# Second part: expert weighting of the attention output moved to after the transpose, with routing weights spread over partitions through DRAM

A Trainium2 kernel in raw Bass, reviewed for correctness before it was run.

## The reference

~~~python
import numpy as np
import jax
import jax.numpy as jnp
def _softmax(x, axis=-1):
    return jax.nn.softmax(x, axis=axis)
def _gelu(x):
    return jax.nn.gelu(x, approximate=True)
def _silu(x):
    return jax.nn.silu(x)
def _sigmoid(x):
    return jax.nn.sigmoid(x)
def _layernorm(x, axis=-1, eps=1e-05):
    m = jnp.mean(x, axis=axis, keepdims=True)
    v = jnp.var(x, axis=axis, keepdims=True)
    return (x - m) / jnp.sqrt(v + eps)
def _scatter_add(tgt, idx, src, axis=0):
    return tgt.at[idx].add(src)
def _segment_sum(src, seg, n):
    return jax.ops.segment_sum(src, seg, n)
kernel_name = 'mk_seq_preln_d1_jaxref_r8_197ccc'
def setup_inputs(seed: int=0):
    np.random.seed(seed)
    _w = jnp.asarray
    def _L0_attn_setup():
        import jax, jax.numpy as jnp
        import numpy as np
        import math
        H = 8
        D = 32
        DEPTH = 1
        LAMBDA_INIT = 0.8 - 0.6 * math.exp(-0.3 * DEPTH)
        EPS = 1e-08
        key = jax.random.key(seed)
        ks = jax.random.split(key, 9)
        B, T, IN_DIM, OUT_DIM = (2, 256, 128, 128)
        E = 2 * H * D
        inp = {'x': jax.random.normal(ks[0], (B, T, IN_DIM), dtype=jnp.float32), 'Wq': jax.random.normal(ks[1], (IN_DIM, E), dtype=jnp.float32) * IN_DIM ** (-0.5), 'Wkv': jax.random.normal(ks[2], (IN_DIM, 2 * E), dtype=jnp.float32) * IN_DIM ** (-0.5), 'Wout': jax.random.normal(ks[3], (E, OUT_DIM), dtype=jnp.float32) * E ** (-0.5), 'lambda_q1': 0.1 * jax.random.normal(ks[4], (D,), dtype=jnp.float32), 'lambda_k1': 0.1 * jax.random.normal(ks[5], (D,), dtype=jnp.float32), 'lambda_q2': 0.1 * jax.random.normal(ks[6], (D,), dtype=jnp.float32), 'lambda_k2': 0.1 * jax.random.normal(ks[7], (D,), dtype=jnp.float32), 'gamma': jnp.ones((2 * D,), dtype=jnp.float32)}
        return inp
    _L0_attn_in = _L0_attn_setup()
    def _L0_ffn_setup():
        import jax, jax.numpy as jnp
        import numpy as np
        HIDDEN = 128
        HEAD_DIM = 64
        N_EXPERTS = 16
        MIN_EXPERTS = 2
        B, T = (4, 256)
        def _normalize(x, axis):
            n = jnp.sqrt(jnp.sum(x * x, axis=axis, keepdims=True))
            return x / jnp.maximum(n, 1e-12)
        def _ste(x):
            hard = jax.lax.stop_gradient((x > 0).astype(x.dtype))
            return hard + x - jax.lax.stop_gradient(x)
        def _gating(hidden_states, sim_matrix, gates):
            b, t, c = hidden_states.shape
            flat = hidden_states.reshape(b * t, c)
            logits = _normalize(flat, -1) @ _normalize(sim_matrix, 0) - jax.nn.sigmoid(gates)
            gated = jax.nn.relu(logits)
            mask = _ste(gated)
            inactive = jnp.sum(mask, axis=1) == 0
            _, fb_idx = jax.lax.top_k(logits, MIN_EXPERTS)
            fb = jnp.zeros_like(mask).at[jnp.arange(b * t)[:, None], fb_idx].set(1.0)
            fb_applied = inactive[:, None] & (fb > 0)
            mask = jnp.where(fb_applied, 1.0, mask)
            masked_logits = jnp.where(mask > 0, gated, -jnp.inf)
            return jax.nn.softmax(masked_logits, axis=-1).reshape(b, t, -1)
        key = jax.random.key(seed)
        ks = jax.random.split(key, 6)
        xav_qkv = float(np.sqrt(6.0 / (HIDDEN + HEAD_DIM)))
        return {'hidden_states': jax.random.normal(ks[0], (B, T, HIDDEN), dtype=jnp.float32), 'sim_matrix': jax.random.normal(ks[1], (HIDDEN, N_EXPERTS), dtype=jnp.float32), 'gates': jnp.zeros((N_EXPERTS,), dtype=jnp.float32), 'q_proj': jax.random.uniform(ks[2], (N_EXPERTS, HIDDEN, HEAD_DIM), jnp.float32, -xav_qkv, xav_qkv), 'k_proj': jax.random.uniform(ks[3], (N_EXPERTS, HIDDEN, HEAD_DIM), jnp.float32, -xav_qkv, xav_qkv), 'v_proj': jax.random.uniform(ks[4], (N_EXPERTS, HIDDEN, HEAD_DIM), jnp.float32, -xav_qkv, xav_qkv), 'o_proj': jax.random.uniform(ks[5], (N_EXPERTS, HEAD_DIM, HIDDEN), jnp.float32, -xav_qkv, xav_qkv)}
    _L0_ffn_in = _L0_ffn_setup()
    _d = {'L0_attn_x': _L0_attn_in['x'], 'L0_attn_Wq': _L0_attn_in['Wq'], 'L0_attn_Wkv': _L0_attn_in['Wkv'], 'L0_attn_Wout': _L0_attn_in['Wout'], 'L0_attn_lambda_q1': _L0_attn_in['lambda_q1'], 'L0_attn_lambda_k1': _L0_attn_in['lambda_k1'], 'L0_attn_lambda_q2': _L0_attn_in['lambda_q2'], 'L0_attn_lambda_k2': _L0_attn_in['lambda_k2'], 'L0_attn_gamma': _L0_attn_in['gamma'], 'L0_ffn_sim_matrix': _L0_ffn_in['sim_matrix'], 'L0_ffn_gates': _L0_ffn_in['gates'], 'L0_ffn_q_proj': _L0_ffn_in['q_proj'], 'L0_ffn_k_proj': _L0_ffn_in['k_proj'], 'L0_ffn_v_proj': _L0_ffn_in['v_proj'], 'L0_ffn_o_proj': _L0_ffn_in['o_proj']}
    _x0 = _d['L0_attn_x']
    _d['L0_attn_x'] = jax.random.normal(jax.random.fold_in(jax.random.key(seed), 1), (4, 1024, 128), dtype=_x0.dtype)
    del _x0
    return _d
def reference(L0_attn_x, L0_attn_Wq, L0_attn_Wkv, L0_attn_Wout, L0_attn_lambda_q1, L0_attn_lambda_k1, L0_attn_lambda_q2, L0_attn_lambda_k2, L0_attn_gamma, L0_ffn_sim_matrix, L0_ffn_gates, L0_ffn_q_proj, L0_ffn_k_proj, L0_ffn_v_proj, L0_ffn_o_proj):
    def _L0_attn_ref(x, Wq, Wkv, Wout, lambda_q1, lambda_k1, lambda_q2, lambda_k2, gamma):
        import jax, jax.numpy as jnp
        import numpy as np
        import math
        H = 8
        D = 32
        DEPTH = 1
        LAMBDA_INIT = 0.8 - 0.6 * math.exp(-0.3 * DEPTH)
        EPS = 1e-08
        B, T, _ = x.shape
        scaling = D ** (-0.5)
        q = (x @ Wq).reshape(B, T, 2 * H, D).transpose(0, 2, 1, 3) * scaling
        kv = x @ Wkv
        k, v = jnp.split(kv, 2, axis=-1)
        k = k.reshape(B, T, 2 * H, D).transpose(0, 2, 1, 3)
        v = v.reshape(B, T, H, 2 * D).transpose(0, 2, 1, 3)
        dots = jnp.einsum('bhqd,bhkd->bhqk', q, k)
        attn_w = jax.nn.softmax(dots.astype(jnp.float32), axis=-1).astype(dots.dtype)
        lam1 = jnp.exp(jnp.sum(lambda_q1 * lambda_k1))
        lam2 = jnp.exp(jnp.sum(lambda_q2 * lambda_k2))
        lam = lam1 - lam2 + LAMBDA_INIT
        attn_w = attn_w.reshape(B, H, 2, T, T)
        attn_w = attn_w[:, :, 0] - lam * attn_w[:, :, 1]
        attn = jnp.einsum('bhqk,bhkd->bhqd', attn_w, v)
        rms = jnp.sqrt(jnp.mean(attn * attn, axis=-1, keepdims=True))
        attn = gamma * (attn / (rms + EPS))
        attn = attn * (1.0 - LAMBDA_INIT)
        attn = attn.transpose(0, 2, 1, 3).reshape(B, T, 2 * H * D)
        return attn @ Wout
    def _L0_ffn_ref(hidden_states, sim_matrix, gates, q_proj, k_proj, v_proj, o_proj):
        import jax, jax.numpy as jnp
        import numpy as np
        HIDDEN = 128
        HEAD_DIM = 64
        N_EXPERTS = 16
        MIN_EXPERTS = 2
        B, T = (4, 256)
        def _normalize(x, axis):
            n = jnp.sqrt(jnp.sum(x * x, axis=axis, keepdims=True))
            return x / jnp.maximum(n, 1e-12)
        def _ste(x):
            hard = jax.lax.stop_gradient((x > 0).astype(x.dtype))
            return hard + x - jax.lax.stop_gradient(x)
        def _gating(hidden_states, sim_matrix, gates):
            b, t, c = hidden_states.shape
            flat = hidden_states.reshape(b * t, c)
            logits = _normalize(flat, -1) @ _normalize(sim_matrix, 0) - jax.nn.sigmoid(gates)
            gated = jax.nn.relu(logits)
            mask = _ste(gated)
            inactive = jnp.sum(mask, axis=1) == 0
            _, fb_idx = jax.lax.top_k(logits, MIN_EXPERTS)
            fb = jnp.zeros_like(mask).at[jnp.arange(b * t)[:, None], fb_idx].set(1.0)
            fb_applied = inactive[:, None] & (fb > 0)
            mask = jnp.where(fb_applied, 1.0, mask)
            masked_logits = jnp.where(mask > 0, gated, -jnp.inf)
            return jax.nn.softmax(masked_logits, axis=-1).reshape(b, t, -1)
        b, t, c = hidden_states.shape
        rw = _gating(hidden_states, sim_matrix, gates)
        q = jnp.einsum('bte,bted->btd', rw, jnp.einsum('btc,ecd->bted', hidden_states, q_proj))
        k = jnp.einsum('bte,bted->btd', rw, jnp.einsum('btc,ecd->bted', hidden_states, k_proj))
        v = jnp.einsum('bte,bted->btd', rw, jnp.einsum('btc,ecd->bted', hidden_states, v_proj))
        scale = 1.0 / jnp.sqrt(jnp.asarray(HEAD_DIM, dtype=q.dtype))
        scores = jnp.einsum('bqd,bkd->bqk', q, k) * scale
        causal = jnp.tril(jnp.ones((t, t), dtype=bool))
        scores = jnp.where(causal, scores, -jnp.inf)
        attn = jnp.einsum('bqk,bkd->bqd', jax.nn.softmax(scores, axis=-1), v)
        mixed = attn[:, :, None, :] * rw[..., None]
        return jnp.einsum('bted,edc->btc', mixed, o_proj)
    x = L0_attn_x
    x = x + _L0_attn_ref(_layernorm(x, axis=-1), L0_attn_Wq, L0_attn_Wkv, L0_attn_Wout, L0_attn_lambda_q1, L0_attn_lambda_k1, L0_attn_lambda_q2, L0_attn_lambda_k2, L0_attn_gamma)
    x = x + _L0_ffn_ref(_layernorm(x, axis=-1), L0_ffn_sim_matrix, L0_ffn_gates, L0_ffn_q_proj, L0_ffn_k_proj, L0_ffn_v_proj, L0_ffn_o_proj)
    return x
_drawn_inputs = setup_inputs
def setup_inputs(seed=0):
    import zlib
    import numpy as np
    out = dict(_drawn_inputs(seed))
    spreads = {'L0_attn_gamma': (1.0, 0.2), 'L0_ffn_gates': (0.0, 0.1)}
    factors = {'L0_attn_lambda_q2': 4.454, 'L0_attn_lambda_k2': 4.239}
    for name, (base, spread) in spreads.items():
        noise = np.random.default_rng([zlib.crc32(name.encode()), seed]).standard_normal(out[name].shape)
        drawn = base * np.exp(spread * noise) if base else spread * noise
        out[name] = jnp.asarray(drawn.astype(out[name].dtype))
    for name, factor in factors.items():
        out[name] = (out[name] * factor).astype(out[name].dtype)
    return out
~~~

## The kernel before

This version passed the check below.

Parts that the change does not touch are left out, as marked.

~~~python
import math
from contextlib import ExitStack
import numpy as np
import concourse.bass as bass
from concourse import mybir
F32 = mybir.dt.float32
F16 = mybir.dt.float16
BF16 = mybir.dt.bfloat16
U32 = mybir.dt.uint32
ALU = mybir.AluOpType
ACT = mybir.ActivationFunctionType
AX = mybir.AxisListType
P = 128
B, T, C = 4, 1024, 128
NT = T // P
H, D = 8, 32
DV = 2 * D
G = H // 2
STEPS = B * G
UNITS = 16
ITERS = STEPS // 2
SLOTS = 2 * UNITS
HALF = T // 2
LAMBDA_INIT = 0.8 - 0.6 * math.exp(-0.3)
QSCALE = D ** -0.5
RMS_EPS = 1e-8
LN_EPS = 1e-5
PROBS = 5
TRANS_LAG = PROBS - 1
ROOT_AFTER = 4
NORM_AFTER = 5
PV_LAG = TRANS_LAG + 8
PV_END = PV_LAG + NT - 1
COPY_LAG = PV_END
ROWS_LAG = COPY_LAG + 1
STAT_LAG = ROWS_LAG + 1
ROOT_LAG = STAT_LAG + 1
NORM_LAG = STAT_LAG + 3
COLS_LAG = NORM_LAG + 1
PROJECT_LAG = COLS_LAG + 1
TAIL_SLOTS = PROJECT_LAG + 3
PROJ_SLOTS = {3: ("v1", 0), 5: ("k0", 1), 7: ("k1", 1), 11: ("v0", 1), 13: ("q0", 2), 15: ("q1", 2)}
ACT_SCALES = (2, 6)
PARTS = ("q0", "q1", "k0", "k1", "v0", "v1")
AHEAD = ("q0", "q1", "k0", "k1", "v0")
FIRST_SLOTS = {0: ("ln", 0), 1: ("ln", 1), 2: ("ln", 2), 4: ("q0", 1), 6: ("q1", 1), 8: ("ln", 3), 9: ("ln", 4), 10: ("ln", 5)}
E, DE = 16, 64
MASKED = -1e30
GATE_LEAST = 1e-12
WSCALE = 64.0
PART2_LAG = 4
X_AHEAD = 2
X_BUFS = 4
EARLY = 3
POOL_BATCHES = (0, 1)
LN2_SLOT = SLOTS + 1
BT = EARLY * NT
RSQ_SHIFT = 2.0 ** 30
RSQ_LEAST = 2.0 ** -64
RMS_SHIFT = 2.0 ** 16
SPLIT_PRODUCTS = ((0, 0), (0, 1), (1, 0))
# ... lines 62 to 87 left out
def block_kernel(nc, x, wq, wkv, wout, lq1, lk1, lq2, lk2, gamma, sim, gates, eq, ek, ev, eo, out):
    ctx = ExitStack()
    with ctx:
        stack_of = {"memory": ctx}
        def sb(name, shape, dt=F32):
            return stack_of["memory"].enter_context(nc.sbuf_tensor(name, shape, dt))
        def ps(name, shape, dt=F32):
            return stack_of["memory"].enter_context(nc.psum_tensor(name, shape, dt))
        def sem(name):
            return ctx.enter_context(nc.semaphore(name))
# ... lines 98 to 167 left out
        kv2 = sb("kv2", [P, NT, 2 * DE])
        kv_first = sb("kv_first", [P, 2 * DE])
        qs = sb("qs", [P, 2, 3, P], F16)
        qkT = sb("qkT", [P, 3, T], F16)
        p2 = prob2[:, 2:4, :]
        p2T = sb("p2T", [P, NT, P])
        nm2 = sb("nm2", [P, 2])
        sum2 = sb("sum2", [P, 2])
        rec2 = sb("rec2", [P, 2])
        mx = prob2[:, 0:2, :].rearrange("p r (e d) -> p r e d", d=DE)
        mxT = sb("mxT", [P, 2, E // 2, P], F16)
        yo = prob1[:, 4, 0:2 * C].rearrange("p (r c) -> p r c", r=2)
        t_ps = ps("t_ps", [P, 2, 512])
        s2_ps = ps("s2_ps", [P, T])
        qkv_ps = ps("qkv_ps", [P, 512])
        qk_ps = ps("qk_ps", [P, 1024], F16)
        o2_ps = ps("o2_ps", [P, 512])
        y_ps = ps("y_ps", [P, 512])
        x_in, const_in = [sem(f"x_in{b}") for b in range(B)], sem("const_in")
# ... lines 187 to 203 left out
        experts_in = sem("experts_in")
        const2_in, iota_ok, mask_ok = sem("const2_in"), sem("iota_ok"), sem("mask_ok")
        g_top, w_scaled, w_hi, w_lo = sem("g_top"), sem("w_scaled"), sem("w_hi"), sem("w_lo")
        c2_v, c2_a, c2_p = sem("c2_v"), sem("c2_a"), sem("c2_p")
        g_sum, g_mean, g_cP, g_cV, g_sq, g_ss, g_y, g_scale, g_nP, g_nV, g_T, g_A, g_V, g_lg, g_v, g_exp, rw_ok = (
            sem("g_" + n) for n in ("sum", "mean", "centred_P", "centred_V", "sq", "ss", "y", "scale", "normed_P",
                                    "normed_V", "T", "A", "V", "lg", "v", "exp", "rw"))
        xT_in = [sem(f"p2_xT_in{n}") for n in range(X_BUFS)]
        (xs_ok, xs_hi, xs_lo, qkv_ok, hi2, lo2, kv_read, kv_first_ok, qkt_ps, qkt_ok, s2_ok, max2, exp2, pT_ps,
         pT_A, pT_V, pv2, rec2_ok, mx_ok, mT_ps, mT_hi, mT_lo, y_ok, y_done) = (sem("p2_" + n) for n in (
            "xs", "xs_hi", "xs_lo", "qkv", "hi", "lo", "kv_read", "kv_first", "qkt_ps", "qkt", "s", "max", "exp",
            "pT_ps", "pT_A", "pT_V", "pv", "rec", "mx", "mT_ps", "mT_hi", "mT_lo", "y", "y_done"))
        stored = [sem("stored0"), sem("stored1")]
        C2V = 12
        GLATE, GNORM, GEXP = 6, 13, 22
        def gate_ps(n, half):
            return (t_ps[:, half, :], s2_ps[:, half * 512:(half + 1) * 512])[n % 2]
        def act_scaled(units):
            return sum(n % 8 in ACT_SCALES for n in range(units))
        def misc_free(eng, s, it, first, last):
            kind, which = misc_fill_before(s, first, last)
            if kind in PARTS:
                read(eng, kind, 2 * it + which)
# ... lines 227 to 234 left out
        def read(eng, part, j):
            eng.wait_ge(v_ok if part[0] == "v" else low_ok[part[0]], 2 * j + int(part[1]) + 1)
        def copy_probT(eng, copy, s, n, it, bank, first, last):
            v = s - TRANS_LAG
            if (first and v < 0) or (last and v >= SLOTS):
                return
            half, u = v // 8, v % 8
            if u == 0 and not (first and half < 2):
                eng.wait_ge(pv_ok, 8 * (4 * it + half - 1))
            eng.wait_ge(trans_ok, 2 * (n - TRANS_LAG) + bank + 1)
            copy(probT[:, half % 2, 4 * bank:4 * bank + 4, u // 4, (u % 4) * P:(u % 4 + 1) * P],
                 trans_ps[:, bank, :].rearrange("p (k q) -> p k q", k=4)).then_inc(probT_ok[bank], 1)
        block = ctx.enter_context(nc.Block())
        @block.sync
        def _(sp):
            def weights(par, column0, done):
                for n, w in enumerate((wq[:, bass.ds(column0, P)], wkv[:, bass.ds(column0, P)],
                                       wkv[:, bass.ds(column0 + H * DV, P)])):
                    sp.dma_start(wg[:, par, n, :], w).then_inc(done, 16)
            sp.dma_start(simn[:, :], sim).then_inc(const2_in, 16)
            sp.dma_start(sgate[:, :], gates.rearrange("(a e) -> a e", a=1).to_broadcast([P, E])).then_inc(const2_in, 16)
            for b in range(B):
                sp.dma_start(resid[:, b * NT:(b + 1) * NT, :],
# ... lines 258 to 261 left out
            for n, v in enumerate((lq1, lk1, lq2, lk2)):
                sp.dma_start(lam_in[:, n, :], v.rearrange("(a d) -> a d", a=1).to_broadcast([P, D])).then_inc(const_in, 16)
            sp.dma_start(gcol[0:DV, :], gamma.rearrange("(d a) -> d a", a=1)).then_inc(const_in, 16)
            sp.dma_start(gcol[DV:P, :], gamma.rearrange("(d a) -> d a", a=1)).then_inc(const_in, 16)
            sp.dma_start(wo_sb[:, :, :], wout.rearrange("(g p) c -> p g c", p=P)).then_inc(const_in, 16)
            out_rows = out.rearrange("b (t p) c -> p (b t) c", p=P)
            def load_step(par, token0, column0):
                weights(par, column0, step_in[par])
                sp.dma_start(xg[:, par, :], xnT[:, bass.ds(token0, T)]).then_inc(step_in[par], 16)
            def stack_rows(kind, par, subs, done):
                dst, base, order = {"q": (qa, 0, (0, 0, 1, 1)), "k": (ka, 2, (0, 1, 0, 1))}[kind]
# ... lines 273 to 276 left out
            def stack(kind, par, j, scored=None):
                halves, tiles = 2 * (j + 1), None if scored is None else 2 * scored
                sp.wait_ge(low_ok[kind], halves)
                if scored is not None:
                    sp.wait_ge(score_ok, tiles)
                stack_rows(kind, par, range(4), stacked[kind])
            for kind in "qk":
                sp.wait_ge(low_ok[kind], 2)
                stack_rows(kind, 0, (0, 1), first_stacked)
            for kind in "qk":
                stack_rows(kind, 0, (2, 3), stacked[kind])
            for par in range(2):
                sp.dma_start(xg[:, par, :], xnT[:, 0:T]).then_inc(step_in[par], 16)
            stack("q", 1, 1)
            def two_steps(it, first, last):
                for k in range(2):
                    j = 2 * it + k
                    if not last:
                        token0, column0 = (j + 2) // G * T, (j + 2) % G * P
                        sp.wait_ge(filled["v1"], j + 1)
                        load_step(k, token0, column0)
                    if not (last and k == 1):
# ... lines 299 to 301 left out
            two_steps(0, True, False)
            sp.wait_ge(ln_late, 6)
            for it in range(1, ITERS - 1):
                two_steps(it, False, False)
            two_steps(ITERS - 1, False, True)
            sp.wait_ge(resid_ok, 2 * STEPS)
            for n, w in enumerate((eq, ek, ev)):
                sp.dma_start(ew[:, :, n * DE:(n + 1) * DE], w.rearrange("e c d -> c e d")).then_inc(experts_in, 16)
            for half in range(2):
                sp.dma_start(eow[half * DE:(half + 1) * DE, :, :],
                             eo.rearrange("(g two) d c -> two d g c", two=2)[half]).then_inc(experts_in, 16)
            def transpose_x(tile):
                r, buf = tile % 2, tile % X_BUFS
                if tile >= X_BUFS:
                    sp.wait_ge(qkv_ok, tile - X_BUFS + 1)
                for part, ready in enumerate((xs_hi, xs_lo)):
                    sp.wait_ge(ready, tile + 1)
                    sp.dma_start_transpose(xsT[:, buf, part, :, :],
                                           xs_split[:, r, part, :, :].rearrange("p e c -> p (e c)")).then_inc(xT_in[buf], 16)
            def store(tile):
                sp.wait_ge(y_done, tile + 1)
                sp.dma_start(out_rows[:, tile:tile + 1, :], yo[:, tile % 2:tile % 2 + 1, :]).then_inc(stored[tile % 2], 16)
            for tile in range(B * NT + X_AHEAD + PART2_LAG):
                if tile < B * NT:
                    transpose_x(tile)
                if tile >= X_AHEAD + PART2_LAG:
                    store(tile - X_AHEAD - PART2_LAG)
            for r in range(2):
                sp.wait_ge(stored[r], 16 * B * NT // 2)
        @block.gpsimd
        def _(pool):
            pool.memset(ident[:, :], 0.0).then_inc(ident_ok, 1)
            pool.wait_ge(ident_ok, 1)
            pool.affine_select(out=ident[:, :], in_=ident[:, :], compare_op=ALU.not_equal, fill=1.0, base=0,
                               pattern=[[-1, P]], channel_multiplier=1).then_inc(ident_ok, 1)
# ... lines 337 to 347 left out
            for i in (identb, identh):
                pool.affine_select(out=i[:, :], in_=i[:, :], compare_op=ALU.not_equal, fill=1.0, base=0,
                                   pattern=[[-1, P]], channel_multiplier=1).then_inc(mask_ok, 1)
            def tokens(ap):
                return ap.unsqueeze(2).to_broadcast([P, NT, C])
            def tiles(ap):
                return ap.rearrange("p (t c) -> p t c", t=NT)
            pool.wait_ge(ln_mean, 1)
# ... lines 356 to 363 left out
            def mix(n, u):
                if n % 8 in ACT_SCALES:
                    pool.wait_ge(scaled_A, act_scaled(n + 1))
                else:
                    pool.wait_ge(c_ok, n + 1)
                    pool.tensor_scalar(prob2[:, n % 4, :], prob2[:, n % 4, :], ccol[:, u:u + 1], 1.0, ALU.mult, ALU.mult).then_inc(scaled_P, 1)
                    pool.wait_ge(scaled_P, n + 1 - act_scaled(n + 1))
                pool.tensor_tensor(prob1[:, n % PROBS, :], prob1[:, n % PROBS, :], prob2[:, n % 4, :], ALU.add).then_inc(mix_ok, 1)
            def root(h):
                ms, y, t, u, eps = (tl[:, k, :] for k in (0, 2, 3, 4, 5))
# ... lines 374 to 433 left out
        def _(pe):
# ... lines 435 to 560 left out
            for n in range(B):
                pe.wait_ge(*((g_nP, n + 1) if n in POOL_BATCHES else (g_nV, n - 1)))
                if n >= 2:
                    pe.wait_ge(g_V, 2 * (n - 1))
                for t in range(NT):
                    mm = pe.transpose(gate_ps(n, t // 4)[:, t % 4 * P:(t % 4 + 1) * P], x2n[:, n * NT + t, :], ident[:, :])
                    if t % 4 == 3:
                        mm.then_inc(g_T, 1)
                if n:
                    gate_logits(n - 1)
            gate_logits(B - 1)
            pe.wait_ge(w_lo, 2)
            pe.wait_ge(rw_ok, 1)
            pe.wait_ge(g_V, 2 * B)
            def tiles2(it, first, last):
                for t in range(NT + PART2_LAG if last else NT):
                    m = NT * it + t
                    def live(lag):
                        return not (first and t < lag) and not (last and t - lag >= NT)
                    def bank_read(bank, before):
                        pT = (pT_A, pT_V)[bank]
                        for what in before:
                            if what == "p" and live(2):
                                return pe.wait_ge(pT, m - 1)
                            if what == "y of m - 1" and live(4):
                                return pe.wait_ge(mT_lo, 2 * (m - 4) + bank + 1)
                    def experts(group):
                        if not live(0):
                            return
                        if group == 0:
                            pe.wait_ge(xT_in[t % X_BUFS], 32 * (NT // X_BUFS * it + t // X_BUFS + 1))
                        if group == 0 and not (first and t == 0):
                            pe.wait_ge(hi2, 2 * m)
                            pe.wait_ge(lo2, 2 * m)
                            pe.wait_ge(kv_read, m)
# ... lines 596 to 600 left out
                            mm.then_inc(qkv_ok, 1)
                    def p_transposes(bank):
                        v = (t - 2) % NT
                        if not live(2):
                            return
                        if bank == 0:
                            pe.wait_ge(exp2, m - 1)
                        if 4 * bank > v:
                            return
                        bank_read(bank, ("y of m - 1",))
                        for kb in range(4 * bank, min(v, 4 * bank + 3) + 1):
                            mm = pe.transpose(t_ps[:, bank, kb % 4 * P:(kb % 4 + 1) * P],
                                              p2[:, v % 2, kb * P:(kb + 1) * P], ident[:, :])
                        mm.then_inc(pT_ps, 2 if v < 4 else 1)
                    def m_transposes(bank):
                        if not live(3):
                            return
                        v = (t - 3) % NT
                        if bank == 0:
                            pe.wait_ge(mx_ok, m - 2)
                        bank_read(bank, ("p", "y of m - 1"))
                        for g in range(4):
                            e = 8 * bank + 2 * g
                            mm = pe.transpose(t_ps[:, bank, g * P:(g + 1) * P],
                                              mx[:, v % 2, e:e + 2, :].rearrange("p e d -> p (e d)"), ident[:, :])
                        mm.then_inc(mT_ps, 1)
                    if live(4):
                        pe.wait_ge(mT_lo, 2 * (m - 3))
                        if not (first and t == 4):
                            pe.wait_ge(y_done, m - 4)
                        for g in range(8):
                            for n, (x_part, w_part) in enumerate(SPLIT_PRODUCTS):
                                mm = pe.matmul(y_ps[:, 0:C], mxT[:, x_part, g, :], eow_split[:, w_part, g, :],
                                               start=g == 0 and n == 0, stop=g == 7 and n == 2)
                        mm.then_inc(y_ok, 1)
                    if live(1):
                        v = (t - 1) % NT
                        pe.wait_ge(hi2, 2 * m)
                        pe.wait_ge(lo2, 2 * m)
# ... lines 640 to 660 left out
                        mm.then_inc(s2_ok, 1)
                    experts(1)
                    if live(2):
                        v = (t - 2) % NT
                        pe.wait_ge(pT_A, m - 1)
                        pe.wait_ge(pT_V, m - 1)
                        pe.wait_ge(kv_read, m - 1)
                        pe.wait_ge(kv_first_ok, it + 1 if t >= 2 else it)
                        if not (first and t == 2):
                            pe.wait_ge(mx_ok, m - 2)
                        for kb in range(v + 1):
                            mm = pe.matmul(o2_ps[:, 0:2 * DE], p2T[:, kb, :], kv2[:, kb, :], start=kb == 0, stop=kb == v)
                        mm.then_inc(pv2, 1)
                    m_transposes(0)
                    m_transposes(1)
                    experts(2)
                    experts(3)
            tiles2(0, True, False)
            for it in range(1, B - 1):
                tiles2(it, False, False)
            tiles2(B - 1, False, True)
        @block.scalar
        def _(act):
            def act_copy(dst, src):
                return act.activation(dst, src, ACT.Copy)
            act.preload_act_table_set("natural_log_exp_and_others")
            def rsqrt_seed(y, l, v, ready, n, done_sem, k):
                act.wait_ge(ready, n)
                act.activation(l, v, ACT.Ln).then_inc(done_sem, 1)
                act.wait_ge(done_sem, k + 1)
                act.activation(y, l, ACT.Exp, scale=-0.5).then_inc(done_sem, 1)
            act.wait_ge(const2_in, 16 * 2)
            act.activation(small[:, 6, :], sgate[:, :], ACT.Exp, scale=-1.0).then_inc(c2_a, 1)
            rsqrt_seed(small[:, 3, :], small[:, 2, :], small[:, 1, :], c2_v, 2, c2_a, 1)
            act.wait_ge(ln_v, 3)
# ... lines 696 to 698 left out
            act.wait_ge(ln_y, 1)
            act.activation(stat[:, 4, 0:NT], stat[:, 3, 0:NT], ACT.Exp, scale=-0.5).then_inc(ln_y, 1)
            act.wait_ge(ln_T, 1)
            act.activation(xnT[:, 0:HALF], trans_ps[:, 0, :], ACT.Copy).then_inc(ln_A, 1)
            def proj_copy(part, j, par, wait_old, src):
                act.wait_ge(filled[part], j + 1)
                kind, half = part[0], int(part[1])
                if kind != "v":
# ... lines 707 to 710 left out
                    act.activation(split[:, 2 * "qk".index(kind), half * HALF:(half + 1) * HALF], src,
                                   ACT.Copy, scale=QSCALE if kind == "q" else 1.0).then_inc(high_ok[kind], 1)
                else:
                    act.activation(v_sb[:, par, half * 4:(half + 1) * 4, :],
                                   src.rearrange("p (t d) -> p t d", t=4), ACT.Copy).then_inc(v_ok, 1)
            for n, part in enumerate(AHEAD):
                proj_copy(part, 0, 0, None, ahead_ps[n])
# ... lines 718 to 724 left out
            act.wait_ge(ln_y, 3)
            act.activation(stat[:, 4, NT:], stat[:, 3, NT:], ACT.Exp, scale=-0.5).then_inc(ln_y, 1)
            def ln2_squares(b):
                act.wait_ge(*((g_cP, b + 1) if b in POOL_BATCHES else (g_cV, b - 1)))
                if b == 0:
                    act.wait_ge(trans_ok, 2 * STEPS * UNITS)
                act.activation(x2sq[:, b, :], x2c[:, b * NT:(b + 1) * NT, :].rearrange("p t c -> p (t c)"),
                               ACT.Square).then_inc(g_sq, 1)
            def slots(it, first, last):
                end = SLOTS - 8 + TAIL_SLOTS if last else SLOTS
                for s in range(end):
# ... lines 736 to 755 left out
                    elif fill and fill[0] == "rows":
# ... lines 757 to 759 left out
                        act.activation(attn_sq[:, :, :, :].rearrange("p t h d -> p (t h d)"), misc_ps[:, :],
                                       ACT.Square, scale=DV ** -0.5).then_inc(attn_copied, 1)
                    elif fill and fill[0] == "cols":
                        act.wait_ge(cols_ok, 4 * it + fill[1] + 1)
                        act.activation(attn_nT[:, :, :].rearrange("p t q -> p (t q)"), misc_ps[:, :],
                                       ACT.Copy).then_inc(attn_nT_ok, 1)
                    copy_probT(act, act_copy, s, n, it, 0, first, last)
                    if n >= 2 and s <= SLOTS + 1 and (n - 2) % 8 in ACT_SCALES:
                        act.wait_ge(c_ok, n - 1)
                        r = (n - 2) % PROBS
                        act.activation(prob2[:, (n - 2) % 4, :], prob2[:, (n - 2) % 4, :], ACT.Copy, scale=ccol[:, r:r + 1]).then_inc(scaled_A, 1)
                    half = half_at(s, ROOT_LAG, first, last)
                    if half is not None:
                        h = 4 * it + half
                        act.activation(tl[:, 5, :], sums[:, half % 4, 0, :], ACT.Copy, scale=RMS_EPS).then_inc(root_A, 1)
                        act.wait_ge(stat_ok, h + 1)
                        if first and half == 0:
                            act.wait_ge(rms_least_ok, 1)
                        act.activation(tl[:, 1, :], tl[:, 0, :], ACT.Ln, bias=rms_least[:, :], scale=RMS_SHIFT).then_inc(root_A, 1)
                        act.wait_ge(root_A, 3 * h + 2)
                        act.activation(tl[:, 2, :], tl[:, 1, :], ACT.Exp, scale=-0.5).then_inc(root_A, 1)
                    if s < SLOTS:
                        softmax(1)
                    half = half_at(s, COPY_LAG, first, last)
                    if half is not None:
                        act.wait_ge(pv_ok, 8 * (4 * it + half + 1))
                        if not (first and half == 0):
                            act.wait_ge(out_ok, 4 * it + half)
                        act.activation(attnT[:, :], attn_ps[:, :], ACT.Copy).then_inc(attnT_ok, 1)
                    if last and s - LN2_SLOT - 3 in range(EARLY):
                        ln2_squares(s - LN2_SLOT - 3)
# ... lines 791 to 796 left out
            def empty_gate(n):
                if n >= 2:
                    act.wait_ge(g_lg, n - 1)
                for half in range(2):
                    act.wait_ge(g_T, 2 * n + half + 1)
                    act.activation(x2T[:, n % 2, 0, half * HALF:(half + 1) * HALF], gate_ps(n, half), ACT.Copy).then_inc(g_A, 1)
            empty_gate(0)
            empty_gate(1)
# ... lines 805 to 810 left out
            for w in (ew, eow):
                act.activation(w[:, :, :], w[:, :, :], ACT.Copy, scale=WSCALE).then_inc(w_scaled, 1)
            for n, (w, split_w) in enumerate(((ew, ew_split), (eow, eow_split))):
                act.wait_ge(w_scaled, n + 1)
                act.activation(split_w[:, 0, :, :], w[:, :, :], ACT.Copy).then_inc(w_hi, 1)
            act.wait_ge(g_v, GEXP)
            act.activation(gl[:, 8, :, :], gl[:, 7, :, :], ACT.Exp).then_inc(g_exp, 1)
            def x_high(m, r):
                act.wait_ge(xs_ok, m + 1)
                act.activation(xs_split[:, r, 0, :, :], xs[:, r, :, :], ACT.Copy).then_inc(xs_hi, 1)
            for m in range(X_AHEAD):
                x_high(m, m % 2)
            def tiles2(it, first, last):
                for t in range(NT + PART2_LAG if last else NT):
                    m = NT * it + t
                    def live(lag):
                        return not (first and t < lag) and not (last and t - lag >= NT)
                    if not (last and t + X_AHEAD >= NT):
                        act.wait_ge(xT_in[t % X_BUFS], 32 * (NT // X_BUFS * it + t // X_BUFS + 1))
                        x_high(m + X_AHEAD, t % 2)
                    if live(1):
                        v = (t - 1) % NT
# ... lines 833 to 835 left out
                        act.activation(qkT[:, :, v * P:(v + 1) * P], qk_ps[:, 0:3 * P].rearrange("p (n q) -> p n q", n=3),
                                       ACT.Copy).then_inc(qkt_ok, 1)
                    if live(2):
                        v = (t - 2) % NT
                        act.wait_ge(pT_ps, 2 * (m - 2) + 1)
                        if not (first and t == 2):
                            act.wait_ge(pv2, m - 2)
                        blocks = min(v + 1, 4)
                        act.activation(p2T[:, 0:blocks, :], t_ps[:, 0, 0:blocks * P].rearrange("p (k q) -> p k q", k=blocks),
                                       ACT.Copy).then_inc(pT_A, 1)
                    if live(1):
                        v = (t - 1) % NT
                        keys = (v + 1) * P
                        act.wait_ge(max2, m)
                        if not (first and t < 3):
                            act.wait_ge(pT_ps, 2 * (m - 2))
                            act.wait_ge(rec2_ok, m - 2)
                        act.activation(p2[:, v % 2, 0:keys], s2_ps[:, 0:keys], ACT.Exp, bias=nm2[:, v % 2:v % 2 + 1],
                                       accum_out=sum2[:, v % 2:v % 2 + 1]).then_inc(exp2, 1)
                    if live(3):
                        for bank in range(2):
                            act.wait_ge(mT_ps, 2 * (m - 3) + bank + 1)
                            if bank == 0 and not (first and t == 3):
                                act.wait_ge(y_ok, m - 3)
                            act.activation(mxT[:, 0, 4 * bank:4 * bank + 4, :],
                                           t_ps[:, bank, :].rearrange("p (g q) -> p g q", g=4), ACT.Copy).then_inc(mT_hi, 1)
                    if live(0):
                        if t == 1:
                            if not first:
                                act.wait_ge(pv2, m - 1)
                            act.wait_ge(kv_read, m)
                            act.activation(kv2[:, 0, :], kv_first[:, :], ACT.Copy).then_inc(kv_first_ok, 1)
                        act.wait_ge(qkv_ok, m + 1)
                        if not (first and t < 2):
                            act.wait_ge(qkt_ps, m - 1)
                        act.activation(qs[:, t % 2, 0, 0:DE], qkv_ps[:, 0:DE], ACT.Copy, scale=DE ** -0.5 / WSCALE).then_inc(hi2, 1)
                        act.activation(qs[:, t % 2, 1, :].rearrange("p (n d) -> p n d", n=2),
                                       qkv_ps[:, DE:2 * DE].unsqueeze(1).to_broadcast([P, 2, DE]), ACT.Copy,
                                       scale=1.0 / WSCALE).then_inc(hi2, 1)
                        if t == 0 and not first:
                            act.wait_ge(kv_first_ok, it)
                        act.activation(kv_first[:, :] if t == 0 else kv2[:, t, :], qkv_ps[:, DE:3 * DE],
                                       ACT.Copy, scale=1.0 / WSCALE).then_inc(kv_read, 1)
            tiles2(0, True, False)
            for it in range(1, B - 1):
# ... lines 881 to 883 left out
        def _(dve):
            def newton(y, v, t, u, sm, base):
# ... lines 886 to 890 left out
                dve.wait_ge(sm, base + 3)
            def tiles(ap):
                return ap.rearrange("p (t c) -> p t c", t=NT)
            def tokens(ap):
                return ap.unsqueeze(2).to_broadcast([P, NT, C])
            links = {}
# ... lines 897 to 1091 left out
            NTB = B * NT
            def per_token(ap):
                return ap.unsqueeze(2).to_broadcast([P, NTB, E])
            def per_expert(ap):
                return ap.unsqueeze(1).to_broadcast([P, NTB, E])
            dve.wait_ge(g_lg, B)
# ... lines 1098 to 1115 left out
            for n in range(2):
                dve.tensor_tensor(gl[:, 2 + n, :, :], per_expert(iota[:, :]),
                                  top2f[:, :, n:n + 1].to_broadcast([P, NTB, E]), ALU.is_equal).then_inc(g_top, 1)
            dve.wait_ge(g_top, 2 * NTB + 3)
            link(dve.tensor_tensor(gl[:, 4, :, :], gl[:, 2, :, :], gl[:, 3, :, :], ALU.add), g_v)
# ... lines 1121 to 1127 left out
            def x_low(m, r):
                dve.wait_ge(xs_hi, m + 1)
                dve.tensor_tensor(xs_split[:, r, 1, :, :], xs[:, r, :, :], xs_split[:, r, 0, :, :],
                                  ALU.subtract).then_inc(xs_lo, 1)
            for m in range(X_AHEAD):
                x_low(m, m % 2)
            def tiles2(it, first, last):
                for t in range(NT + PART2_LAG if last else NT):
                    m = NT * it + t
                    def live(lag):
                        return not (first and t < lag) and not (last and t - lag >= NT)
                    if not (last and t + X_AHEAD >= NT):
                        x_low(m + X_AHEAD, t % 2)
                    if live(4):
                        v = (t - 4) % NT
                        dve.wait_ge(y_ok, m - 3)
                        if not (first and t < 6):
                            dve.wait_ge(stored[v % 2], 16 * (4 * it + (t - 6) // 2 + 1))
                        dve.scalar_tensor_tensor(out=yo[:, v % 2:v % 2 + 1, :], in0=y_ps[:, 0:C].unsqueeze(1), scalar=1.0 / WSCALE,
                                                 in1=resid[:, bass.ds(m - 4, 1), :], op0=ALU.mult, op1=ALU.add).then_inc(y_done, 1)
                    if live(2):
                        v = (t - 2) % NT
                        if v >= 4:
                            dve.wait_ge(pT_ps, 2 * (m - 1))
                            if not (first and t == 2):
                                dve.wait_ge(pv2, m - 2)
                            dve.tensor_copy(p2T[:, 4:v + 1, :],
                                            t_ps[:, 1, 0:(v - 3) * P].rearrange("p (k q) -> p k q", k=v - 3)).then_inc(pT_V, 1)
                        else:
                            dve.sem_inc(pT_V, 1)
                    if live(1):
                        v = (t - 1) % NT
                        dve.wait_ge(s2_ok, m)
                        dve.tensor_reduce(nm2[:, v % 2:v % 2 + 1], s2_ps[:, 0:(v + 1) * P], AX.X, ALU.max, negate=True).then_inc(max2, 1)
                    if live(2):
                        v = (t - 2) % NT
                        dve.wait_ge(exp2, m - 1)
                        dve.reciprocal(rec2[:, v % 2:v % 2 + 1], sum2[:, v % 2:v % 2 + 1]).then_inc(rec2_ok, 1)
                        dve.wait_ge(pv2, m - 1)
                        dve.wait_ge(rec2_ok, m - 1)
                        if not (first and t < 4):
                            dve.wait_ge(mT_ps, 2 * (m - 3))
                        dve.scalar_tensor_tensor(out=mx[:, v % 2, :, :], in0=o2_ps[:, DE:2 * DE].unsqueeze(1).to_broadcast([P, E, DE]),
                                                 scalar=rec2[:, v % 2:v % 2 + 1],
                                                 in1=rw_all[:, bass.ds(m - 2, 1), :].rearrange("p a e -> p e a").to_broadcast([P, E, DE]),
                                                 op0=ALU.mult, op1=ALU.mult).then_inc(mx_ok, 1)
                    if live(3):
                        for bank in range(2):
                            dve.wait_ge(mT_hi, 2 * (m - 3) + bank + 1)
                            dve.tensor_tensor(mxT[:, 1, 4 * bank:4 * bank + 4, :],
                                              t_ps[:, bank, :].rearrange("p (g q) -> p g q", g=4),
                                              mxT[:, 0, 4 * bank:4 * bank + 4, :], ALU.subtract).then_inc(mT_lo, 1)
                    if live(0):
                        dve.wait_ge(hi2, 2 * (m + 1))
                        dve.wait_ge(kv_read, m + 1)
                        dve.scalar_tensor_tensor(out=qs[:, t % 2, 0, DE:2 * DE], in0=qkv_ps[:, 0:DE], scalar=DE ** -0.5 / WSCALE,
                                                 in1=qs[:, t % 2, 0, 0:DE], op0=ALU.mult, op1=ALU.subtract).then_inc(lo2, 1)
                        dve.scalar_tensor_tensor(out=qs[:, t % 2, 2, :].rearrange("p (n d) -> p n d", n=2),
                                                 in0=qkv_ps[:, DE:2 * DE].unsqueeze(1).to_broadcast([P, 2, DE]), scalar=1.0 / WSCALE,
                                                 in1=qs[:, t % 2, 1, :].rearrange("p (n d) -> p n d", n=2),
                                                 op0=ALU.mult, op1=ALU.subtract).then_inc(lo2, 1)
            tiles2(0, True, False)
            for it in range(1, B - 1):
                tiles2(it, False, False)
            tiles2(B - 1, False, True)
_INS = ["L0_attn_x", "L0_attn_Wq", "L0_attn_Wkv", "L0_attn_Wout", "L0_attn_lambda_q1", "L0_attn_lambda_k1",
        "L0_attn_lambda_q2", "L0_attn_lambda_k2", "L0_attn_gamma", "L0_ffn_sim_matrix", "L0_ffn_gates",
        "L0_ffn_q_proj", "L0_ffn_k_proj", "L0_ffn_v_proj", "L0_ffn_o_proj"]
def kernel(**inputs):
# ... lines 1197 to 1200 left out
    for name in _INS:
        a = np.ascontiguousarray(inputs[name])
        arrays[f"in_{name}"] = a
        args.append(nc.dram_tensor(f"in_{name}", a.shape, mybir.dt.from_np(a.dtype), kind="ExternalInput").ap())
    out = nc.dram_tensor("out_0", (B, T, C), F32, kind="ExternalOutput").ap()
# ... lines 1206 to 1209 left out
~~~

## The change

The old code built a 16-expert weighted copy of every tile's attention output and transposed all eight 128-column groups on TensorE. The new code normalises the output once into `oo`, duplicates it over two 64-column halves and transposes it once. It then multiplies the result by routing weights that already lie along the free axis. Those weights are transposed once for all tokens, written to the DRAM scratch `rw_rows`, and broadcast per tile into the double-buffered `rw_spread` by DMA. This removes seven transposes per tile and frees `t_ps` for the probability transposes alone.

~~~diff
--- before.py
+++ after.py
@@ -48,8 +48,9 @@
 MASKED = -1e30
 GATE_LEAST = 1e-12
 WSCALE = 64.0
 PART2_LAG = 4
+SPREAD_LAG = 3
 X_AHEAD = 2
 X_BUFS = 4
 EARLY = 3
 POOL_BATCHES = (0, 1)
@@ -173,9 +174,13 @@
         p2T = sb("p2T", [P, NT, P])
         nm2 = sb("nm2", [P, 2])
         sum2 = sb("sum2", [P, 2])
         rec2 = sb("rec2", [P, 2])
-        mx = prob2[:, 0:2, :].rearrange("p r (e d) -> p r e d", d=DE)
+        rw_spread = prob2[:, 0:2, :].rearrange("p r (g q) -> p r g q", q=P)
+        rwT = gl[:, 0, :, :].rearrange("p t e -> p (t e)")
+        mT = gl[:, 2:4, :, :].rearrange("p k t e -> p (k t e)").rearrange("p (g q) -> p g q", q=P)
+        oo = gl[:, 4, 0:2 * P // E, :].rearrange("p t e -> p (t e)").rearrange("p (r c) -> p r c", r=2)
+        rw_rows = nc.dram_tensor("rw_rows", (B, P, P), F32).ap()
         mxT = sb("mxT", [P, 2, E // 2, P], F16)
         yo = prob1[:, 4, 0:2 * C].rearrange("p (r c) -> p r c", r=2)
         t_ps = ps("t_ps", [P, 2, 512])
         s2_ps = ps("s2_ps", [P, T])
@@ -209,12 +214,15 @@
             sem("g_" + n) for n in ("sum", "mean", "centred_P", "centred_V", "sq", "ss", "y", "scale", "normed_P",
                                     "normed_V", "T", "A", "V", "lg", "v", "exp", "rw"))
         xT_in = [sem(f"p2_xT_in{n}") for n in range(X_BUFS)]
         (xs_ok, xs_hi, xs_lo, qkv_ok, hi2, lo2, kv_read, kv_first_ok, qkt_ps, qkt_ok, s2_ok, max2, exp2, pT_ps,
-         pT_A, pT_V, pv2, rec2_ok, mx_ok, mT_ps, mT_hi, mT_lo, y_ok, y_done) = (sem("p2_" + n) for n in (
+         pT_A, pT_V, pv2, rec2_ok, mT_hi, mT_lo, y_ok, y_done) = (sem("p2_" + n) for n in (
             "xs", "xs_hi", "xs_lo", "qkv", "hi", "lo", "kv_read", "kv_first", "qkt_ps", "qkt", "s", "max", "exp",
-            "pT_ps", "pT_A", "pT_V", "pv", "rec", "mx", "mT_ps", "mT_hi", "mT_lo", "y", "y_done"))
+            "pT_ps", "pT_A", "pT_V", "pv", "rec", "mT_hi", "mT_lo", "y", "y_done"))
         stored = [sem("stored0"), sem("stored1")]
+        rwT_ps, rwT_ok, rwT_out = sem("rwT_ps"), sem("rwT_ok"), sem("rwT_out")
+        spread_in = (sem("spread_in_0"), sem("spread_in_1"))
+        o_copied, oT_ok, mul_ok = sem("p2_o_copied"), sem("p2_oT"), sem("p2_mul")
         C2V = 12
         GLATE, GNORM, GEXP = 6, 13, 22
         def gate_ps(n, half):
             return (t_ps[:, half, :], s2_ps[:, half * 512:(half + 1) * 512])[n % 2]
@@ -317,14 +325,28 @@
                 for part, ready in enumerate((xs_hi, xs_lo)):
                     sp.wait_ge(ready, tile + 1)
                     sp.dma_start_transpose(xsT[:, buf, part, :, :],
                                            xs_split[:, r, part, :, :].rearrange("p e c -> p (e c)")).then_inc(xT_in[buf], 16)
+            sp.wait_ge(rwT_ok, 1)
+            sp.dma_start(rw_rows.rearrange("b r q -> r b q"), rwT.rearrange("p (b q) -> p b q", b=B)).then_inc(rwT_out, 16)
+            def spread_weights(tile):
+                if tile == 0:
+                    sp.wait_ge(rwT_out, 16)
+                if tile >= 2:
+                    sp.wait_ge(mul_ok, tile - 1)
+                b, t = divmod(tile, NT)
+                rows = rw_rows[b, t * E:(t + 1) * E, :].rearrange("(g two) q -> two g q", two=2)
+                for two in range(2):
+                    sp.dma_start(rw_spread[two * DE:(two + 1) * DE, tile % 2, :, :],
+                                 rows[two:two + 1].to_broadcast([DE, E // 2, P])).then_inc(spread_in[tile % 2], 16)
             def store(tile):
                 sp.wait_ge(y_done, tile + 1)
                 sp.dma_start(out_rows[:, tile:tile + 1, :], yo[:, tile % 2:tile % 2 + 1, :]).then_inc(stored[tile % 2], 16)
             for tile in range(B * NT + X_AHEAD + PART2_LAG):
                 if tile < B * NT:
                     transpose_x(tile)
+                if 0 <= tile - SPREAD_LAG < B * NT:
+                    spread_weights(tile - SPREAD_LAG)
                 if tile >= X_AHEAD + PART2_LAG:
                     store(tile - X_AHEAD - PART2_LAG)
             for r in range(2):
                 sp.wait_ge(stored[r], 16 * B * NT // 2)
@@ -571,20 +593,17 @@
             gate_logits(B - 1)
             pe.wait_ge(w_lo, 2)
             pe.wait_ge(rw_ok, 1)
             pe.wait_ge(g_V, 2 * B)
+            for b in range(B):
+                mm = pe.transpose(t_ps[:, 0, b * P:(b + 1) * P], rw_all[:, b * NT:(b + 1) * NT, :].rearrange("p t e -> p (t e)"),
+                                  ident[:, :])
+            mm.then_inc(rwT_ps, 1)
             def tiles2(it, first, last):
                 for t in range(NT + PART2_LAG if last else NT):
                     m = NT * it + t
                     def live(lag):
                         return not (first and t < lag) and not (last and t - lag >= NT)
-                    def bank_read(bank, before):
-                        pT = (pT_A, pT_V)[bank]
-                        for what in before:
-                            if what == "p" and live(2):
-                                return pe.wait_ge(pT, m - 1)
-                            if what == "y of m - 1" and live(4):
-                                return pe.wait_ge(mT_lo, 2 * (m - 4) + bank + 1)
                     def experts(group):
                         if not live(0):
                             return
                         if group == 0:
@@ -606,29 +625,26 @@
                         if bank == 0:
                             pe.wait_ge(exp2, m - 1)
                         if 4 * bank > v:
                             return
-                        bank_read(bank, ("y of m - 1",))
+                        if m == 2:
+                            pe.wait_ge(rwT_ok, 1)
+                        else:
+                            pe.wait_ge((pT_A, pT_V)[bank], m - 2)
                         for kb in range(4 * bank, min(v, 4 * bank + 3) + 1):
                             mm = pe.transpose(t_ps[:, bank, kb % 4 * P:(kb % 4 + 1) * P],
                                               p2[:, v % 2, kb * P:(kb + 1) * P], ident[:, :])
                         mm.then_inc(pT_ps, 2 if v < 4 else 1)
-                    def m_transposes(bank):
-                        if not live(3):
-                            return
-                        v = (t - 3) % NT
-                        if bank == 0:
-                            pe.wait_ge(mx_ok, m - 2)
-                        bank_read(bank, ("p", "y of m - 1"))
-                        for g in range(4):
-                            e = 8 * bank + 2 * g
-                            mm = pe.transpose(t_ps[:, bank, g * P:(g + 1) * P],
-                                              mx[:, v % 2, e:e + 2, :].rearrange("p e d -> p (e d)"), ident[:, :])
-                        mm.then_inc(mT_ps, 1)
+                    if live(3) or live(4):
+                        if m >= 5:
+                            pe.wait_ge(y_done, m - 4)
+                        if m >= 4:
+                            pe.wait_ge(mul_ok, m - 3)
+                    if live(3):
+                        pe.wait_ge(o_copied, m - 2)
+                        pe.transpose(y_ps[:, P:2 * P], oo[:, (m - 3) % 2, :], ident[:, :]).then_inc(oT_ok, 1)
                     if live(4):
-                        pe.wait_ge(mT_lo, 2 * (m - 3))
-                        if not (first and t == 4):
-                            pe.wait_ge(y_done, m - 4)
+                        pe.wait_ge(mT_lo, m - 3)
                         for g in range(8):
                             for n, (x_part, w_part) in enumerate(SPLIT_PRODUCTS):
                                 mm = pe.matmul(y_ps[:, 0:C], mxT[:, x_part, g, :], eow_split[:, w_part, g, :],
                                                start=g == 0 and n == 0, stop=g == 7 and n == 2)
@@ -666,14 +682,12 @@
                         pe.wait_ge(pT_V, m - 1)
                         pe.wait_ge(kv_read, m - 1)
                         pe.wait_ge(kv_first_ok, it + 1 if t >= 2 else it)
                         if not (first and t == 2):
-                            pe.wait_ge(mx_ok, m - 2)
+                            pe.wait_ge(o_copied, m - 2)
                         for kb in range(v + 1):
                             mm = pe.matmul(o2_ps[:, 0:2 * DE], p2T[:, kb, :], kv2[:, kb, :], start=kb == 0, stop=kb == v)
                         mm.then_inc(pv2, 1)
-                    m_transposes(0)
-                    m_transposes(1)
                     experts(2)
                     experts(3)
             tiles2(0, True, False)
             for it in range(1, B - 1):
@@ -819,8 +833,10 @@
                 act.wait_ge(xs_ok, m + 1)
                 act.activation(xs_split[:, r, 0, :, :], xs[:, r, :, :], ACT.Copy).then_inc(xs_hi, 1)
             for m in range(X_AHEAD):
                 x_high(m, m % 2)
+            act.wait_ge(rwT_ps, 1)
+            act.activation(rwT, t_ps[:, 0, :], ACT.Copy).then_inc(rwT_ok, 1)
             def tiles2(it, first, last):
                 for t in range(NT + PART2_LAG if last else NT):
                     m = NT * it + t
                     def live(lag):
@@ -842,8 +858,13 @@
                             act.wait_ge(pv2, m - 2)
                         blocks = min(v + 1, 4)
                         act.activation(p2T[:, 0:blocks, :], t_ps[:, 0, 0:blocks * P].rearrange("p (k q) -> p k q", k=blocks),
                                        ACT.Copy).then_inc(pT_A, 1)
+                    if live(3):
+                        act.wait_ge(mul_ok, m - 2)
+                        if m >= 4:
+                            act.wait_ge(y_ok, m - 3)
+                        act.activation(mxT[:, 0, :, :], mT, ACT.Copy).then_inc(mT_hi, 1)
                     if live(1):
                         v = (t - 1) % NT
                         keys = (v + 1) * P
                         act.wait_ge(max2, m)
@@ -851,15 +872,16 @@
                             act.wait_ge(pT_ps, 2 * (m - 2))
                             act.wait_ge(rec2_ok, m - 2)
                         act.activation(p2[:, v % 2, 0:keys], s2_ps[:, 0:keys], ACT.Exp, bias=nm2[:, v % 2:v % 2 + 1],
                                        accum_out=sum2[:, v % 2:v % 2 + 1]).then_inc(exp2, 1)
-                    if live(3):
-                        for bank in range(2):
-                            act.wait_ge(mT_ps, 2 * (m - 3) + bank + 1)
-                            if bank == 0 and not (first and t == 3):
-                                act.wait_ge(y_ok, m - 3)
-                            act.activation(mxT[:, 0, 4 * bank:4 * bank + 4, :],
-                                           t_ps[:, bank, :].rearrange("p (g q) -> p g q", g=4), ACT.Copy).then_inc(mT_hi, 1)
+                    if live(2):
+                        act.wait_ge(pv2, m - 1)
+                        act.wait_ge(rec2_ok, m - 1)
+                        if m >= 4:
+                            act.wait_ge(oT_ok, m - 3)
+                        act.activation(oo[:, m % 2, :].rearrange("p (n d) -> p n d", n=2),
+                                       o2_ps[:, DE:2 * DE].unsqueeze(1).to_broadcast([P, 2, DE]), ACT.Copy,
+                                       scale=rec2[:, m % 2:m % 2 + 1]).then_inc(o_copied, 1)
                     if live(0):
                         if t == 1:
                             if not first:
                                 act.wait_ge(pv2, m - 1)
@@ -1144,8 +1166,15 @@
                         if not (first and t < 6):
                             dve.wait_ge(stored[v % 2], 16 * (4 * it + (t - 6) // 2 + 1))
                         dve.scalar_tensor_tensor(out=yo[:, v % 2:v % 2 + 1, :], in0=y_ps[:, 0:C].unsqueeze(1), scalar=1.0 / WSCALE,
                                                  in1=resid[:, bass.ds(m - 4, 1), :], op0=ALU.mult, op1=ALU.add).then_inc(y_done, 1)
+                    if live(3):
+                        dve.wait_ge(oT_ok, m - 2)
+                        dve.wait_ge(spread_in[(m - 3) % 2], 32 * ((m - 3) // 2 + 1))
+                        if m >= 4:
+                            dve.wait_ge(mT_lo, m - 3)
+                        dve.tensor_tensor(mT, y_ps[:, P:2 * P].unsqueeze(1).to_broadcast([P, E // 2, P]),
+                                          rw_spread[:, (m - 3) % 2, :, :], ALU.mult).then_inc(mul_ok, 1)
                     if live(2):
                         v = (t - 2) % NT
                         if v >= 4:
                             dve.wait_ge(pT_ps, 2 * (m - 1))
@@ -1162,22 +1191,11 @@
                     if live(2):
                         v = (t - 2) % NT
                         dve.wait_ge(exp2, m - 1)
                         dve.reciprocal(rec2[:, v % 2:v % 2 + 1], sum2[:, v % 2:v % 2 + 1]).then_inc(rec2_ok, 1)
-                        dve.wait_ge(pv2, m - 1)
-                        dve.wait_ge(rec2_ok, m - 1)
-                        if not (first and t < 4):
-                            dve.wait_ge(mT_ps, 2 * (m - 3))
-                        dve.scalar_tensor_tensor(out=mx[:, v % 2, :, :], in0=o2_ps[:, DE:2 * DE].unsqueeze(1).to_broadcast([P, E, DE]),
-                                                 scalar=rec2[:, v % 2:v % 2 + 1],
-                                                 in1=rw_all[:, bass.ds(m - 2, 1), :].rearrange("p a e -> p e a").to_broadcast([P, E, DE]),
-                                                 op0=ALU.mult, op1=ALU.mult).then_inc(mx_ok, 1)
                     if live(3):
-                        for bank in range(2):
-                            dve.wait_ge(mT_hi, 2 * (m - 3) + bank + 1)
-                            dve.tensor_tensor(mxT[:, 1, 4 * bank:4 * bank + 4, :],
-                                              t_ps[:, bank, :].rearrange("p (g q) -> p g q", g=4),
-                                              mxT[:, 0, 4 * bank:4 * bank + 4, :], ALU.subtract).then_inc(mT_lo, 1)
+                        dve.wait_ge(mT_hi, m - 2)
+                        dve.tensor_tensor(mxT[:, 1, :, :], mT, mxT[:, 0, :, :], ALU.subtract).then_inc(mT_lo, 1)
                     if live(0):
                         dve.wait_ge(hi2, 2 * (m + 1))
                         dve.wait_ge(kv_read, m + 1)
                         dve.scalar_tensor_tensor(out=qs[:, t % 2, 0, DE:2 * DE], in0=qkv_ps[:, 0:DE], scalar=DE ** -0.5 / WSCALE,
~~~

## The check

The check is the build for the chip, then a run in the instruction-level simulator with its race detector on. The run must end, and the outputs must be finite and agree with the reference within bounds. The ways it can end:

A. it passes
B. a data race: two accesses to the same memory (SBUF, PSUM or DRAM) that nothing orders, a PSUM bank conflict among them
C. a semaphore race: a wait that different increments can meet, or an increment or clear that is not ordered with a wait and can change what the wait sees
D. deadlock or hang: instructions wait on each other for ever, whether the build finds the cycle, the simulator stops, or the run times out
E. NaN or inf turns up in an output or on the way
F. wrong values: finite, but they differ from the reference by more than the check allows
G. a read of memory that was never written or still holds another tile's data, or an access out of bounds
H. the build refuses the kernel: no space, an operand or instruction that the hardware rules do not allow, or a check of the builder such as low-precision accumulation
I. the chip stops the program with an error

## The review, before the run

Notation: tile k is the (k+1)th increment of each once-per-tile semaphore. All loops are unrolled, with m running 0..35.

**Bank `y_ps`, the riskiest place.** It now holds both y (0:128) and the transposed output (128:256).
- In trip m, PE writes oT(m-3) and then y(m-4).
- Before that it waits `y_done >= m-4` (y(m-5) read) and `mul_ok >= m-3` (oT(m-4) read). Both DVE reads from the previous trip are therefore finished.
- `oT_ok` fires while y(m-4) is still being written to the same bank. DVE, however, waits `y_ok >= m-3` for the evacuation before it reaches the multiply, so it reads only after PE has left the bank.
- At m=3 there is no y. At m=35 only y remains, and `mul_ok >= 32` equals the total.
- The y group's `start` clears written-bits over the bank but keeps oT's data (Trainium skill, PSUM page). Packing several transposes into one `t_ps` bank already relied on this.

**`t_ps`.**
- The four routing transposes use bank 0 after `g_V 2*B` and `rw_ok`.
- The first probability transpose (m=2) waits `rwT_ok`. Later ones wait `pT_A`/`pT_V >= m-2`, which the previous trip's PV already required.
- Bank 1 is first used at m=6, after four `sem_inc` on `pT_V`.

**`o2_ps`, `oo`, `rec2`.**
- ACT copies tile m-2 after `pv2 >= m-1` and `rec2_ok >= m-1`. PE overwrites `o2_ps` only after `o_copied >= m-2`.
- Slot `oo[m % 2]` last held tile m-4, and `oT_ok >= m-3` covers its read. PE reads `(m-3) % 2`, which matches.
- `rec2` now has an ACT reader. DVE's rewrite for tile m-2 follows its wait `oT_ok >= m-2`, which implies `o_copied >= m-2`, so the read for tile m-4 is done.

**`mT`, `mxT`.**
- The multiply waits `mT_lo >= m-3`, and that subtraction waited for ACT's `mT_hi`, so both old readers are done.
- ACT's high part waits `y_ok >= m-3`. The low part follows DVE's own `y_ok` wait.

**`rw_spread`.**
- Each tile adds 32 to `spread_in[k % 2]`, and the wait `32 * ((m - 3) // 2 + 1)` is exact.
- Reloading a slot waits `mul_ok >= tile - 1`, which is tile-2's multiply.
- The two DMAs fill all 128 partitions. The `rw_rows` write is complete before its first read (`rwT_out, 16`).

**Deadlock.**
- DVE trip m needs sync index m. That needs xs parts and `mul_ok`/`y_done` from DVE and ACT trip m-2, and `qkv_ok` from PE trip m-4.
- PE's start of trip m needs only trip m-1.
- ACT's `mul_ok >= m-2` needs DVE's multiply in the same trip, which needs PE's opening oT and y. No cycle was found.
- `rwT_ok` needs PE's preamble and the first two `x_high` calls, neither of which waits for sync's transposes.

**Layout.** Routing row `t*E + e` splits as e = 2g + two, and partition is two*64 + d. This matches the `eow` load `"(g two) d c -> two d g c"`. `mT` is [P, 8, 128] and `oo` is [P, 2, 128], both contiguous views.

**Uninitialised reads.** `oo`, `mT`, `rw_spread` and `rw_rows` are fully written before use.

**Build.** The multiply has one PSUM input. The DRAM broadcast resembles the gates load. Semaphores grow by six net, and SBUF does not grow.

**Numerics.** The products and the hi/lo split are unchanged; only the order of scaling moves.

**Least trust.** The reuse of `gl[:, 0]`, `gl[:, 2:4]` and `gl[:, 4]` is the weakest point. The allocations of `gl` and `rw_all`, and what Pool reads while making `xs`, are not shown. The writes all follow `rw_ok`, so the gating chain itself is finished. Only a hidden alias or a Pool read of these planes would break it.

Chances: A 80%, B 6%, C 2%, D 3%, E 1%, F 3%, G 2%, H 3%, I 0%.

Forecast: A

## The result

The version passed the check. It also gave the right result on a Trainium2 chip.

## Why

The version passed the check and gave the right result on the chip. No run with a part left out is shown. The orderings below are read from the code, and every slip named is not run.

**`y_ps`, one bank for two results.** In trip m, PE transposes `oo` for tile m-3 into columns 128:256, then accumulates y for tile m-4 into columns 0:128.
- Before either write, PE waits `pe.wait_ge(y_done, m - 4)` and `pe.wait_ge(mul_ok, m - 3)`. These cover both DVE reads of the previous trip.
- In the final trip, m = 35, the second wait asks for 32, exactly the number of tiles.
- `oT_ok` rises while y is still to be written to the same bank. DVE's multiply stays clear because `dve.wait_ge(y_ok, m - 3)`, in the y evacuation, stands before the multiply in DVE's code.
- Slip: with the multiply placed above the evacuation, `oT_ok` alone would let DVE read the bank while PE writes y, a bank conflict.
- The group's `start` clears written-bits, not data, so the transposed output survives.

**`rw_rows` and `rw_spread`.**
- The weights go to DRAM by one DMA and come back by others on the same queue. `sp.wait_ge(rwT_out, 16)` orders the two. The Trainium skill's DMA page says that queue order does not. Slip: without that wait, the first reads could be stale.
- Each tile adds 32 to `spread_in[tile % 2]` through two DMAs, and DVE waits `32 * ((m - 3) // 2 + 1)`. For tile 0 that is 32, for tile 2 it is 64, on the same semaphore.
- The next pair on a slot is issued only after `sp.wait_ge(mul_ok, tile - 1)`, so increments of two pairs never mix. Slip: one semaphore for both slots would let a later tile's early increments fill an earlier tile's count.

**`oo` and `rec2`.** ACT fills `oo[:, m % 2, :]` with tile m-2, and `oT_ok >= m - 3` shows that tile m-4 has been transposed. DVE rewrites `rec2` after `oT_ok >= m - 2`, which PE raises only after `o_copied`, so ACT's older read is finished.

**`mT` and `mxT`.** DVE overwrites `mT` after `mT_lo >= m - 3`. That subtraction waited for ACT's `mT_hi`, so both readers of the previous tile are done. ACT's `y_ok >= m - 3` and DVE's own earlier `y_ok` wait protect the halves of `mxT` that PE was reading.

**No cycle.** In trip m, DVE's code runs evacuation, multiply, maximum, reciprocal, subtraction. ACT's runs the `mxT` copy, exponential, `oo` copy.
- ACT's copy waits for the multiply, and DVE's subtraction, later in code, waits for the copy.
- ACT's exponential waits for the maximum, which stands before the subtraction.
- DVE's evacuation waits for a store that sits behind `spread_weights(m - 3)` in sync's code. That call asks for `mul_ok >= m - 4`, a multiply two trips earlier.

**Layout.** Rows are `t*E + e` with e = 2g + two, and partition `two*DE + d`. This is the split used to load `eow`. Slip: `"(two g) q"` in place of `"(g two) q"` would give finite, wrong values.

**Not settled.** The pass shows that reusing planes 0, 2, 3 and 4 of `gl` did no harm in the runs made. The first such write follows PE's wait on `rw_ok`, but which wait covers each earlier user of those planes is not pinned down here. The speed effect is not shown either.

## On a chip

A simulator pass leaves open how DMA completions and PSUM bank accesses interleave in real time. The DRAM round trip through `rw_rows` and the shared `y_ps` bank are among the new places that depend on it, by the skill's DMA and PSUM pages. Here the chip gave the right result, which covers the run made and not every timing.

## The review in hindsight

The forecast A was right. The deciding step was the work on `y_ps`: it saw that "`oT_ok` fires while y(m-4) is still being written to the same bank" and closed it with DVE's earlier `y_ok` wait, instead of stopping at the disjoint columns. The exact count for `spread_in` and the reload wait on `mul_ok` closed another new hazard.

The deadlock paragraph reached the right answer and included the sync queue's `y_done` waits, and its "DVE trip m needs sync index m" covers, without naming it, DVE's wait on `stored`, which now sits behind `spread_weights` in sync's code.

It put least trust in the reuse of `gl`. That was reasonable, and the pass shows that no harm came of it.

## What to carry to other kernels

When two results come to share a PSUM bank, check the reader against every access to the bank by another engine, not only against the semaphore of its own columns; the order of code on the reading engine may be what closes the gap. When data goes through DRAM and back, look for a wait on the first DMA's full count before the second is issued. For double-buffered DMA targets, use one semaphore per slot and check that the reload waits for the last reader.
